# A change to a kernel

A Trainium2 kernel in raw Bass. Each change is traced through the code before it is run; then its result is given, and at the end why.

## The inputs

The reference program's inputs, by name, type and shape:

~~~text
x: float32 [8, 256, 256]
ctx_1024: float32 [8, 77, 256]
mask_BxSxS2_ik0: int32 [8, 256, 77]
mask_Bx1xSxS2_ff0: float32 [8, 1, 256, 77]
L0_attn_Wq: float32 [256, 1024]
L0_attn_Wk: float32 [256, 1024]
L0_attn_Wv: float32 [256, 1024]
L0_attn_Wo: float32 [1024, 256]
L0_xattn_Wq: float32 [256, 256]
L0_xattn_bq: float32 [256]
L0_xattn_Wk: float32 [256, 256]
L0_xattn_bk: float32 [256]
L0_xattn_Wv: float32 [256, 256]
L0_xattn_bv: float32 [256]
L0_xattn_Wo: float32 [256, 256]
L0_xattn_bo: float32 [256]
L0_ffn_router_w: float32 [8, 256]
L0_ffn_W1: float32 [8, 256, 1024]
L0_ffn_b1: float32 [8, 1024]
L0_ffn_W2: float32 [8, 1024, 256]
L0_ffn_b2: float32 [8, 256]
L1_attn_W_in: float32 [1024, 256]
L1_attn_conv_w: float32 [512, 1, 4]
L1_attn_conv_b: float32 [512]
L1_attn_W_g: float32 [1024, 512]
L1_attn_b_g: float32 [1024]
L1_attn_forget_base: float32 [512]
L1_attn_W_out: float32 [256, 512]
L1_xattn_w_q: float32 [256, 256]
L1_xattn_b_q: float32 [256]
L1_xattn_w_k: float32 [256, 256]
L1_xattn_b_k: float32 [256]
L1_xattn_w_v: float32 [256, 256]
L1_xattn_b_v: float32 [256]
L1_xattn_w_o: float32 [256, 256]
L1_xattn_b_o: float32 [256]
L1_ffn_w1: float32 [1024, 256]
L1_ffn_b1: float32 [1024]
L1_ffn_w2: float32 [256, 1024]
L1_ffn_b2: float32 [256]
~~~

## The kernel

This version passes the check below. Parts that the changes do not touch are left out, as marked.

~~~python
from contextlib import ExitStack
import numpy as np
import concourse.bass as bass
from concourse import mybir
F32 = mybir.dt.float32
F16 = mybir.dt.float16
BF16 = mybir.dt.bfloat16
I32 = mybir.dt.int32
ALU = mybir.AluOpType
ACT = mybir.ActivationFunctionType
AX = mybir.AxisListType
P = 128
BATCH, SEQ, DIM = 8, 256, 256
# ... lines 14 to 21 left out
class Ring:
    def __init__(self, steps, first, last, ahead):
        self.steps, self.first, self.last, self.ahead = steps, first, last, ahead
# ... lines 25 to 51 left out
        if first(b) and kind in self.ahead:
# ... lines 53 to 60 left out
    def wait_read(self, engine, free, steps, b):
# ... lines 62 to 65 left out
        for bank, uses in last.items():
            engine.wait_ge(free[bank], uses + 1)
# ... lines 68 to 74 left out
class Norm:
    def __init__(self, ctx, nc, tag, half):
        def sb(name, shape):
            return ctx.enter_context(nc.sbuf_tensor(f"{tag}_{name}", shape, F32))
        def sem(name):
            return ctx.enter_context(nc.semaphore(f"{tag}_{name}"))
# ... lines 81 to 101 left out
    def apply(self, dve, b, t, out):
        dve.wait_ge(self.rstd_ready, b * TPB + t + 1)
        dve.tensor_scalar(out, self.res[:, t], self.mv[:, t, 0:1], self.rstd[:, t],
                          ALU.subtract, ALU.mult).then_inc(self.ln_done, 1)
def first(b):
    return isinstance(b, int) and b == 0
# ... lines 108 to 111 left out
PSCALE = 4096.0
# ... lines 113 to 133 left out
def window_attention(nc, x_dram, xt_dram, wqkv_dram, wo_dram, rope_dram, ident, half, X, next_loads):
    with ExitStack() as ctx:
        def sb(name, shape, dt=F32):
            return ctx.enter_context(nc.sbuf_tensor("wa_" + name, shape, dt))
        def sem(name):
            sems.append(nc.alloc_semaphore("wa_" + name))
            return sems[-1]
        sems = []
        wh = sb("wh", [P, KT_, QKV], F16)
        wl = sb("wl", [P, KT_, QKV], F16)
        wo = sb("wo", [P, HEADS * HD // P, DIM])
        woh = sb("woh", [P, HEADS * HD // P, DIM], F16)
        wol = sb("wol", [P, HEADS * HD // P, DIM], F16)
# ... lines 147 to 149 left out
        xh = sb("xh", [P, 2, KT_, SEQ], F16)
        xl = sb("xl", [P, 2, KT_, SEQ], F16)
# ... lines 152 to 154 left out
        vh = [sb(f"vh{k}", [P, TPB, HEADS, HD + 1], F16) for k in range(2)]
        vl = [sb(f"vl{k}", [P, TPB, HEADS, HD + 1], F16) for k in range(2)]
        probs = [sb(f"probs{k}", [P, 2, SEQ]) for k in range(4)]
        minus_top = sb("minus_top", [P, 2, GH, 2])
        pth = [sb(f"pth{k}", [P, 2 * SEQ], F16) for k in range(4)]
        ptl = [sb(f"ptl{k}", [P, 2 * SEQ], F16) for k in range(4)]
        inv = sb("inv", [P, 2, TPB, 2])
        heads_out = sb("heads_out", [P, TPB, HEADS, HD])
        ht_high = [sb(f"ht_high{k}", [P, HEADS // 2, SEQ], F16) for k in range(2)]
        ht_low = [sb(f"ht_low{k}", [P, HEADS // 2, SEQ], F16) for k in range(2)]
# ... lines 165 to 167 left out
        t_bank = [ctx.enter_context(nc.psum_tensor(f"wa_turned{k}", [P, 512], F32)) for k in range(2)]
# ... lines 169 to 195 left out
        probs_high = sem("probs_high")
        probs_low = sem("probs_low")
# ... lines 198 to 234 left out
        def _(pool):
            identity(pool, ident, consts, 1).then_inc(consts, 1)
# ... lines 237 to 273 left out
        def _(act):
            def split_w(c):
                act.wait_ge(w_loaded[c], 16)
                act.activation(wh[:, :, c * 512:(c + 1) * 512], w_stage(c), ACT.Copy, scale=SCALE).then_inc(w_high, 1)
            def split_x(b, par):
                act.wait_ge(x_loaded[par], 8 * (b - par) + 16)
                act.activation(xh[:, par], x_stage[:, par], ACT.Copy, scale=SCALE).then_inc(x_high, 1)
            def exponential(b, g, i):
# ... lines 282 to 286 left out
                for t in range(TPB):
                    ins = act.activation(probs[2 * (u % 2) + t][:, h, t * WINDOW:t * WINDOW + SPAN],
# ... lines 289 to 291 left out
            def probs_to_high(b, u):
                for h in range(2):
# ... lines 294 to 297 left out
                    act.activation(spans(pth[k][:]), spans(t_bank[h][:]), ACT.Copy, scale=PSCALE).then_inc(probs_high, 1)
            def value(b, par, i, n):
                t, c = divmod(i, 2)
                act.wait_ge(misc_full, n + 1)
                act.activation(vh[par][:, t, 8 * c:8 * c + 8, 0:HD], m_bank[:].rearrange("p (h d) -> p h d", h=8),
                               ACT.Copy, scale=1.0 / SCALE).then_inc(v_high, 1)
            def heads(b, par, i, n):
                act.wait_ge(misc_full, n + 1)
                act.activation(ht_high[par][:, 2 * i:2 * i + 2], m_bank[:].rearrange("p (h q) -> p h q", h=2),
                               ACT.Copy, scale=SCALE).then_inc(heads_high, 1)
            def batch(b, par, before=True, after=True, splits=True):
                for g in range(GROUPS):
# ... lines 310 to 322 left out
                    if first(b) and g == 0:
                        act.wait_ge(wo_loaded, 16)
                        act.activation(woh[:], wo[:], ACT.Copy, scale=SCALE).then_inc(wo_high, 1)
# ... lines 326 to 344 left out
        def _(dve):
            def split_w(c):
                cols = slice(c * 512, (c + 1) * 512)
                dve.wait_ge(w_high, c + 1)
                dve.scalar_tensor_tensor(out=wl[:, :, cols], in0=w_stage(c), scalar=SCALE,
                                         in1=wh[:, :, cols], op0=ALU.mult, op1=ALU.subtract).then_inc(w_low, 1)
            def split_x(b, par):
                dve.wait_ge(x_high, b + 1)
                dve.scalar_tensor_tensor(out=xl[:, par], in0=x_stage[:, par], scalar=SCALE,
                                         in1=xh[:, par], op0=ALU.mult, op1=ALU.subtract).then_inc(x_low, 1)
# ... lines 355 to 367 left out
            def value_low(b, par, i, n):
                t, c = divmod(i, 2)
                dve.wait_ge(v_high, b * 4 + i + 1)
                dve.scalar_tensor_tensor(out=vl[par][:, t, 8 * c:8 * c + 8, 0:HD],
                                         in0=m_bank[:].rearrange("p (h d) -> p h d", h=8), scalar=1.0 / SCALE,
                                         in1=vh[par][:, t, 8 * c:8 * c + 8, 0:HD], op0=ALU.mult,
                                         op1=ALU.subtract).then_inc(misc_free, 1)
# ... lines 375 to 382 left out
            def heads_low(b, par, i):
                dve.wait_ge(heads_high, b * 4 + i + 1)
                dve.scalar_tensor_tensor(out=ht_low[par][:, 2 * i:2 * i + 2], in0=m_bank[:].rearrange("p (h q) -> p h q", h=2),
                                         scalar=SCALE, in1=ht_high[par][:, 2 * i:2 * i + 2], op0=ALU.mult,
                                         op1=ALU.subtract).then_inc(misc_free, 1)
# ... lines 388 to 401 left out
            def probs_rest(b, u):
                for h in range(2):
                    k = 2 * (u % 2) + h
                    dve.wait_ge(probs_high, b * 16 + 2 * u + h + 1)
                    dve.scalar_tensor_tensor(out=spans(ptl[k][:]), in0=spans(t_bank[h][:]), scalar=PSCALE,
                                             in1=spans(pth[k][:]), op0=ALU.mult, op1=ALU.subtract).then_inc(probs_low, 1)
            def batch(b, par, before=True, after=True, splits=True):
                for g in range(GROUPS):
# ... lines 410 to 420 left out
                    probs_rest(b, 2 * g)
# ... lines 422 to 426 left out
                    probs_rest(b, 2 * g + 1)
# ... lines 428 to 435 left out
                    if first(b) and g == 0:
                        dve.wait_ge(wo_high, 1)
                        dve.scalar_tensor_tensor(out=wol[:], in0=wo[:], scalar=SCALE, in1=woh[:], op0=ALU.mult,
                                                 op1=ALU.subtract).then_inc(wo_low, 1)
# ... lines 440 to 444 left out
            for k in range(4):
                dve.memset(probs[k][:], 0.0)
                dve.memset(pth[k][:], 0.0)
                ins = dve.memset(ptl[k][:], 0.0)
# ... lines 449 to 479 left out
        def _(pe):
# ... lines 481 to 519 left out
            def heads(b, i, n):
                misc(n)
                pe.wait_ge(normed, b * 8 + 2 * i + 2)
                for j in range(2):
                    for t in range(TPB):
                        pair = 2 * i + j
                        ins = pe.transpose(m_bank[:, (2 * j + t) * P:(2 * j + t + 1) * P],
                                           heads_out[:, t, 2 * pair:2 * pair + 2].rearrange("p h d -> p (h d)"), ident[:])
# ... lines 528 to 538 left out
            def score(b, par, g):
# ... lines 540 to 547 left out
                for i in range(GH):
                    pe.matmul(s_bank[i][:, 0:2 * SPAN], ident_bf[:], band[:].rearrange("p t s -> p (t s)"),
                              start=True, stop=False, skip_group_check=True)
                for part in range(2):
                    for t in range(TPB):
                        for i in range(GH):
                            rows = slice(FREQS * i, FREQS * (i + 1))
                            ins = pe.matmul(s_bank[i][:, t * SPAN:(t + 1) * SPAN], q[rows, g, part, t * P:(t + 1) * P],
                                            k[rows, g, part, t * WINDOW:t * WINDOW + SPAN], start=False,
                                            stop=(part == 1 and t == TPB - 1), skip_group_check=True)
                ins.then_inc(scores, 1)
            def turn_probs(b, u):
                for h in range(2):
                    pe.wait_ge(exped, GH * (GROUPS * b + u // 2) + 2 * (u % 2) + h + 1)
                    if not (first(b) and u == 0):
                        pe.wait_ge(probs_low, b * 16 + 2 * u + h - 1)
                    for j in range(2):
                        for t in range(TPB):
                            ins = pe.transpose(t_bank[h][:, j * SEQ + t * P:j * SEQ + (t + 1) * P],
                                               probs[2 * (u % 2) + t][:, h, j * P:(j + 1) * P], ident[:])
                    ins.then_inc(probs_t, 1)
            def weigh(b, u, par):
                pe.wait_ge(probs_low, b * 16 + 2 * u + 2)
# ... lines 571 to 574 left out
                for t in range(TPB):
                    for h in range(2):
                        k = 2 * (u % 2) + h
                        n = 0
                        for j in range(2):
                            q = slice(j * SEQ + t * P, j * SEQ + (t + 1) * P)
                            for a, v in ((pth[k], vh[par]), (pth[k], vl[par]), (ptl[k], vh[par])):
# ... lines 582 to 631 left out
CTX = 77
CH, CD = 16, 16
UH = 4
HALF = UH * CD
UNITS = TPB * CH // UH
PAIRS = UNITS // 2
# ... lines 638 to 650 left out
    first=[("key", 0), ("value", 0), ("tokens", 0), ("query", 0)],
# ... lines 652 to 654 left out
class CrossWeights:
    def __init__(self, ctx, nc, tag, additive):
        self.tag, self.additive = tag, additive
        def sb(name, shape, dt=F32):
            return ctx.enter_context(nc.sbuf_tensor(f"{tag}_{name}", shape, dt))
# ... lines 660 to 662 left out
        self.mask = sb("mask", [P, TILES, CTX], F32 if additive else I32)
# ... lines 664 to 667 left out
def cross_attention(nc, weights, ctx_dram, ident, half, X, next_loads=None, table=None):
    tag, additive = weights.tag, weights.additive
    w, bias, rows, mask = weights.w, weights.bias, weights.rows, weights.mask
    with ExitStack() as ctx:
        def sb(name, shape, dt=F32):
            return ctx.enter_context(nc.sbuf_tensor(f"{tag}_{name}", shape, dt))
        def sem(name):
            sems.append(nc.alloc_semaphore(f"{tag}_{name}"))
            return sems[-1]
        sems = []
        context = [sb(f"context{k}", [P, KT_, CTX]) for k in range(2)]
# ... lines 679 to 684 stand in the diff
        km = [sb(f"km{k}", [P, KT_, CH // KT_, CTX]) for k in range(2)]
        v = sb("v", [P, CH, CD])
        vh = [sb(f"vh{k}", [P, CH, CD + 1], F16) for k in range(2)]
        vl = [sb(f"vl{k}", [P, CH, CD + 1], F16) for k in range(2)]
        z = [sb(f"z{k}", [P, 2 * UH, CTX]) for k in range(2)]
        top = sb("top", [P, 2, 2 * UH])
        probs = [sb(f"probs{k}", [P, UH, CTX]) for k in range(2)]
        pth = [sb(f"pth{k}", [P, UH * P], F16) for k in range(2)]
        ptl = [sb(f"ptl{k}", [P, UH * P], F16) for k in range(2)]
        inv = sb("inv", [P, TPB, CH])
        o = sb("o", [P, TPB, CH, CD])
# ... lines 696 to 699 left out
        t_bank = [ctx.enter_context(nc.psum_tensor(f"{tag}_turned{k}", [P, 512], F32)) for k in range(2)]
# ... lines 701 to 706 left out
        ones = sem("ones")
        full = [sem("full0"), sem("full1")]
        free = [sem("free0"), sem("free1")]
        key_masked = sem("key_masked")
        v_high = sem("v_high")
        v_low = sem("v_low")
        token_sum = sem("token_sum")
        scores = sem("scores")
        masked = sem("masked")
        maxed = sem("maxed")
        shift = sem("shift")
# ... lines 718 to 727 stand in the diff
            bank, uses = CA.place(kind, i, b)
            engine.wait_ge(full[bank], uses + 1)
        def both(batch):
            def run(engine):
                batch(0, 0, before=False)
                with engine.Fori(0, BATCH // 2 - 1) as i:
                    batch(2 * i + 1, 1)
                    batch(2 * i + 2, 0)
                batch(BATCH - 1, 1, after=False)
            return run
        block_scope = ExitStack()
        block = block_scope.enter_context(nc.Block())
        @block.sync
        def _(sp):
            def load_context(b, par):
                sp.dma_start(context[par][:], ctx_dram[:, :, bass.ds(b * CTX, CTX)]).then_inc(context_loaded[par], 16)
# ... lines 744 to 764 left out
        def _(pool):
# ... lines 766 to 776 left out
            def mask_keys(b, par, g):
                wait_read(pool, [("key", 0)], b)
                pool.tensor_tensor(km[par][:, g], kb[:, g].unsqueeze(1).broadcast_to((P, CH // KT_, CTX)),
                                   head_of[:].unsqueeze(2).broadcast_to((P, CH // KT_, CTX)), ALU.mult).then_inc(key_masked, 1)
            def subtract(b, c):
                pool.wait_ge(maxed, b * PAIRS + c // 2 + 1)
                k = c // 2 % 2
                heads = slice(UH * (c % 2), UH * (c % 2 + 1))
                pool.tensor_tensor(z[k][:, heads], z[k][:, heads], top[:, k, heads].unsqueeze(2).broadcast_to((P, UH, CTX)),
                                   ALU.subtract).then_inc(shift, 1)
# ... lines 787 to 791 left out
            def batch(b, par, before=True, after=True):
                for c in range(UNITS):
                    if c < UNITS - 2:
                        subtract(b, c + 2)
                    elif after:
                        subtract(b + 1, c + 2 - UNITS)
# ... lines 798 to 807 left out
            subtract(0, 0)
            subtract(0, 1)
# ... lines 810 to 812 left out
        def _(act):
            act.wait_ge(weights.loaded, 64)
            def step(b, par, kind, i, bank, uses):
# ... lines 816 to 819 left out
                if kind == "tokens":
                    ins = act.activation(xt[par][:], src[:].rearrange("p (g q) -> p g q", g=KT_), ACT.Copy)
# ... lines 822 to 824 left out
                elif kind == "key":
                    if not first(b):
                        act.wait_ge(key_masked, b * KT_)
                    for g in range(KT_):
                        ins = act.activation(kb[:, g], src[:, g * CTX:(g + 1) * CTX], ACT.Identity, bias=bias[:, 1, g:g + 1])
                elif kind == "heads":
                    ins = act.activation(ot[:, i], src[:, 0:DIM].rearrange("p (g q) -> p g q", g=KT_), ACT.Copy)
                ins.then_inc(free[bank], 1)
            def value_high(b, par):
                wait_read(act, [("value", 0)], b)
                act.activation(vh[par][0:CTX, :, 0:CD], v[0:CTX], ACT.Copy, scale=SCALE).then_inc(v_high, 1)
            def power(b, c):
                k = c % 2
                act.wait_ge(shift, b * UNITS + c + 1)
                if not (first(b) and c < 2):
                    act.wait_ge(probs_t, b * UNITS + c - 1)
                act.activation(probs[k][:], z[c // 2 % 2][:, UH * k:UH * (k + 1)], ACT.Exp, scale=1.0 if additive else CD ** -0.5).then_inc(exped, 1)
            def batch(b, par, before=True, after=True):
                for c in range(UNITS):
                    k = c % 2
                    act.wait_ge(probs_t, b * UNITS + c + 1)
                    if not (first(b) and c < 2):
                        act.wait_ge(weighted, b * UNITS + c - 1)
                    act.activation(pth[k][0:CTX], t_bank[k][0:CTX], ACT.Copy, scale=PSCALE).then_inc(probs_high, 1)
                    if c < UNITS - 1:
                        power(b, c + 1)
                    elif after:
                        power(b + 1, 0)
# ... lines 853 to 858 stand in the diff
            for kind, i, bank, uses in CA.prologue():
                step(0, 0, kind, i, bank, uses)
            value_high(0, 0)
            power(0, 0)
            both(batch)(act)
            for kind, i, bank, uses in CA.epilogue():
# ... lines 865 to 870 stand in the diff
            ins.then_inc(ones, 1)
            dve.wait_ge(weights.loaded, 64)
            def value(b, par, bank, uses):
                dve.wait_ge(full[bank], uses + 1)
                if not first(b):
                    dve.wait_ge(v_low, b)
                dve.tensor_tensor(v[0:CTX], shared[bank][0:CTX, 0:DIM].rearrange("p (h d) -> p h d", h=CH),
                                  rows[0:CTX, 0].rearrange("p (h d) -> p h d", h=CH), ALU.add).then_inc(free[bank], 1)
            def value_low(b, par):
                dve.wait_ge(v_high, b + 1)
                dve.scalar_tensor_tensor(out=vl[par][0:CTX, :, 0:CD], in0=v[0:CTX], scalar=SCALE,
                                         in1=vh[par][0:CTX, :, 0:CD], op0=ALU.mult, op1=ALU.subtract).then_inc(v_low, 1)
            def mask_scores(b, c):
                k = c // 2 % 2
                dve.wait_ge(scores, b * PAIRS + c // 2 + 1)
                if not (first(b) and c < 4):
                    dve.wait_ge(exped, b * UNITS + c - 2)
                s = s_banks[:, :, 0:CTX]
                m = at(mask if additive else limit, b * TPB + c // (UNITS // TPB)).unsqueeze(1).broadcast_to((P, 2 * UH, CTX))
                if additive:
                    ins = dve.scalar_tensor_tensor(out=z[k][:], in0=s, scalar=CD ** -0.5, in1=m, op0=ALU.mult, op1=ALU.add)
                else:
                    ins = dve.tensor_tensor(z[k][:], s, m, ALU.min)
                ins.then_inc(masked, 1)
            def take_maximum(b, c):
                k = c // 2 % 2
# ... lines 897 to 906 stand in the diff
                dve.reciprocal(inv[:, t], o_bank[t][:, :, CD:CD + 1].squeeze(2)).then_inc(inverted, 1)
                dve.wait_ge(inverted, b * TPB + t + 1)
                if not first(b):
                    wait_read(dve, [("heads", t)], b - 1)
                dve.tensor_tensor(o[:, t], o_bank[t][:, :, 0:CD], inv[:, t].unsqueeze(2).broadcast_to((P, CH, CD)),
                                  ALU.mult).then_inc(normed, 1)
            def residual(b, t, bank, uses):
                dve.wait_ge(full[bank], uses + 1)
                dve.wait_ge(token_sum, b * TPB + t + 1)
                dve.tensor_tensor(norm.res[:, t], shared[bank][:, 0:DIM], xb[:, t], ALU.add).then_inc(free[bank], 1)
                dve.wait_ge(free[bank], uses + 1)
                norm.statistics(dve, b, t)
            def batch(b, par, before=True, after=True):
                for c in range(UNITS):
                    two_on = (b, c + 2) if c < UNITS - 2 else (b + 1, c + 2 - UNITS) if after else None
                    if two_on and c % 2 == 0:
                        mask_scores(*two_on)
                        take_maximum(*two_on)
                    if c == 5:
                        normalise(b, 0)
# ... lines 927 to 933 stand in the diff
                        if kind == "mix":
                            residual(b + CA.serves(kind, i), i, bank, uses)
                    if c == 5 and before:
                        norm.apply(dve, b - 1, 1, at(X, (b - 1) * TPB + 1))
                    if c == 3 and after:
                        value_low(b + 1, 1 - par)
            for kind, i, bank, uses in CA.prologue():
                if kind == "value":
                    value(0, 0, bank, uses)
            value_low(0, 0)
            if not additive:
# ... lines 945 to 958 left out
        def _(pe):
            def step(b, par, kind, i, bank, uses):
# ... lines 961 to 963 left out
                if kind == "tokens":
                    pe.wait_ge(staged[par], 8 * (b - par) + 16)
                    for g in range(KT_):
                        for t in range(TPB):
                            ins = pe.transpose(dst[:, g * SEQ + t * P:g * SEQ + (t + 1) * P],
                                               xs[par][:, t, g * P:(g + 1) * P], ident[:])
# ... lines 970 to 975 left out
                elif kind == "key":
                    pe.wait_ge(context_loaded[par], 8 * (b - par) + 16)
                    for g in range(KT_):
                        for k in range(KT_):
                            ins = pe.matmul(dst[:, g * CTX:(g + 1) * CTX], w[:, 1, k, g * P:(g + 1) * P],
                                            context[par][:, k], start=(k == 0), stop=(k == KT_ - 1))
                elif kind == "value":
                    for k in range(KT_):
                        ins = pe.matmul(dst[0:CTX, 0:DIM], context[par][:, k], w[:, 2, k],
                                        start=(k == 0), stop=(k == KT_ - 1))
                elif kind == "heads":
                    pe.wait_ge(normed, b * TPB + i + 1)
                    for g in range(KT_):
                        ins = pe.transpose(dst[:, g * P:(g + 1) * P],
                                           o[:, i, g * 8:(g + 1) * 8].rearrange("p h d -> p (h d)"), ident[:])
# ... lines 991 to 995 left out
            def score_pair(b, c, par):
                t, part = divmod(c, UNITS // TPB)
                g = part // 2
                if c == 0:
                    wait_read(pe, [("query", 0)], b)
                    pe.wait_ge(key_masked, (b + 1) * KT_)
                if not (first(b) and c == 0):
                    pe.wait_ge(masked, b * PAIRS + c // 2)
                for k in range(2):
                    rows = slice(HALF * k, HALF * (k + 1))
                    ins = pe.matmul(s_banks[:, UH * k:UH * (k + 1), 0:CTX], q[par][rows, g, t * P:(t + 1) * P],
                                    km[par][rows, g, UH * k:UH * (k + 1)], start=True, stop=True)
                ins.then_inc(scores, 1)
            def turn_probs(b, c):
# ... lines 1010 to 1022 stand in the diff
                    pe.wait_ge(normed, b * TPB + t - 1)
                for h in range(UH):
                    head = UH * (c % (UNITS // TPB)) + h
                    cols = slice(h * P, (h + 1) * P)
                    for n, (a, x) in enumerate(((pth[k], vh[par]), (pth[k], vl[par]), (ptl[k], vh[par]))):
                        ins = pe.matmul(o_bank[t][:, head, 0:CD + 1], a[0:CTX, cols], x[0:CTX, head],
                                        start=(n == 0), stop=(n == 2))
                ins.then_inc(weighted, 1)
            def batch(b, par, before=True, after=True):
                for c in range(UNITS):
                    turn_probs(b, c)
                    for kind, i, bank, uses in CA.slot(c, b):
                        d = CA.serves(kind, i)
                        step(b + d, (par + d) % 2, kind, i, bank, uses)
                    if c > 0:
# ... lines 1038 to 1043 stand in the diff
                        score_pair(b + 1, c - 5, 1 - par)
            pe.wait_ge(weights.loaded, 64)
            for kind, i, bank, uses in CA.prologue():
                step(0, 0, kind, i, bank, uses)
            score_pair(0, 0, 0)
            score_pair(0, 2, 0)
            both(batch)(pe)
            weigh(BATCH - 1, UNITS - 1, 1)
            for kind, i, bank, uses in CA.epilogue():
                step(BATCH - 1, 1, kind, i, bank, uses)
        block_scope.close()
        nc.clear_and_free_semaphores(sems)
# ... lines 1056 to 1072 left out
HSCALE = 16.0
CHUNKS = 4
class Slots:
# ... lines 1076 to 1088 left out
    def wait_filled(self, engine):
        engine.wait_ge(self.zeroed, 16 * FILLS)
def route(nc, router_dram, slots, ident, X, slot, starts, ahead_of_experts, binary):
    with ExitStack() as ctx:
        binary.hold(ctx, nc)
        def sb(name, shape, dt=F32):
            return ctx.enter_context(nc.sbuf_tensor("rt_" + name, shape, dt))
        def sem(name):
            return ctx.enter_context(nc.semaphore("rt_" + name))
        router = sb("router", [P, KT_, EXPERTS])
        before = sb("before", [P, P])
        after = sb("after", [P, P])
        before_bf = sb("before_bf", [P, P], BF16)
        ones_bf = sb("ones_bf", [P, P], BF16)
        ones = sb("ones", [P, TILES])
# ... lines 1104 to 1108 left out
        router_h = sb("router_h", [P, KT_, EXPERTS], F16)
        router_l = sb("router_l", [P, KT_, EXPERTS], F16)
        xh = [sb(f"xh{k}", [P, KT_, 2 * P], F16) for k in range(2)]
        xl = [sb(f"xl{k}", [P, KT_, 2 * P], F16) for k in range(2)]
# ... lines 1113 to 1192 left out
        def _(pool):
# ... lines 1194 to 1203 left out
            pool.memset(ones[:], 1.0).then_inc(consts, 1)
# ... lines 1205 to 1220 left out
        def _(act):
            act.wait_ge(router_loaded, 16)
            act.activation(router_h[:], router[:], ACT.Copy, scale=SCALE).then_inc(router_high, 1)
            for j in range(TILES // 2):
# ... lines 1225 to 1227 left out
                act.activation(xh[j % 2][:], x_bank[j % 2][:], ACT.Copy, scale=SCALE).then_inc(x_high, 1)
            act.wait_ge(gap_ready, 1)
            act.activation(power[:], gap[:], ACT.Exp, scale=UNSCALE).then_inc(power_ready, 1)
            for n in range(4):
                act.wait_ge(keys_turned, n + 1)
                act.activation(keys[:, n * 512:(n + 1) * 512], k_bank[:, n * 512:(n + 1) * 512], ACT.Copy).then_inc(keys_ready, 1)
# ... lines 1234 to 1249 left out
        def _(dve):
# ... lines 1251 to 1259 left out
            dve.scalar_tensor_tensor(out=router_l[:], in0=router[:], scalar=SCALE, in1=router_h[:],
                                     op0=ALU.mult, op1=ALU.subtract).then_inc(router_low, 1)
            for j in range(TILES // 2):
                dve.wait_ge(x_high, j + 1)
                dve.scalar_tensor_tensor(out=xl[j % 2][:], in0=x_bank[j % 2][:], scalar=SCALE, in1=xh[j % 2][:],
                                         op0=ALU.mult, op1=ALU.subtract).then_inc(x_low, 1)
# ... lines 1266 to 1269 left out
            dve.tensor_tensor(gap[:], l, wide(best[:]), ALU.subtract).then_inc(gap_ready, 1)
# ... lines 1271 to 1283 left out
            then(dve.tensor_tensor(offset_bf[:, SIGNED], offset_bf[:, SIGNED], half_bf[:, SIGNED], ALU.subtract))
# ... lines 1285 to 1301 left out
            then(dve.tensor_tensor(own_gap[:], keys[:].rearrange("p (t q) -> p t q", q=P),
                                   key[:].unsqueeze(2).broadcast_to((P, TILES, P)), ALU.subtract))
# ... lines 1304 to 1323 left out
            then(dve.tensor_tensor_scan(upto[:], ones[:], total, 0.0, ALU.mult, ALU.add))
            then(dve.tensor_tensor(place[:], r_bank[:, 48:50].rearrange("p a e -> p (a e)"), upto[:], ALU.add))
            then(dve.scalar_tensor_tensor(out=place[:], in0=place[:], scalar=float(BASE), in1=total, op0=ALU.add, op1=ALU.subtract))
# ... lines 1327 to 1334 left out
        def _(pe):
            for j in range(TILES // 2):
                if j >= 2:
                    pe.wait_ge(x_low, j - 1)
                for t in range(2):
                    for g in range(KT_):
                        ins = pe.transpose(x_bank[j % 2][:, g, t * P:(t + 1) * P], X[:, 2 * j + t, g * P:(g + 1) * P], ident[:])
# ... lines 1342 to 1346 left out
            for j in range(TILES):
                ins = pe.transpose(k_bank[:, j * P:(j + 1) * P], key[:, j:j + 1].broadcast_to((P, P)), ident[:])
# ... lines 1349 to 1352 left out
            pe.matmul(r_bank[:, 0:TILES].rearrange("p t e -> p (t e)"), ones_bf[:], offset_bf[:].rearrange("p t e -> p (t e)"),
                      start=True, stop=False, skip_group_check=True)
            def row(j, table, share):
                for i in range(TILES):
                    if i != j:
                        ins = pe.matmul(r_bank[:, i], table[:, i * P:(i + 1) * P], share[:, j],
                                        start=False, stop=False, skip_group_check=True)
# ... lines 1360 to 1370 left out
            for j in range(TILES):
                for n, table in enumerate((own_before, own_after)):
                    ins = pe.matmul(r_bank[:, j], table[:, j], onehot_bf[:, j], start=False,
                                    stop=(j == TILES - 1 and n == 1), skip_group_check=True)
# ... lines 1375 to 1379 left out
def experts(nc, router_dram, w1_dram, w2_dram, bias_dram, slots, slot, ident, X, next_loads, gates, binary):
    with ExitStack() as ctx:
        def sb(name, shape, dt=F32):
            return ctx.enter_context(nc.sbuf_tensor("ex_" + name, shape, dt))
        def sem(name):
            return ctx.enter_context(nc.semaphore("ex_" + name))
# ... lines 1386 to 1388 left out
        w1h = [sb(f"w1h{k}", [P, KT_, FF], F16) for k in range(2)]
        w1l = [sb(f"w1l{k}", [P, KT_, FF], F16) for k in range(2)]
        w2h = [sb(f"w2h{k}", [P, FT, DIM], F16) for k in range(2)]
        w2l = [sb(f"w2l{k}", [P, FT, DIM], F16) for k in range(2)]
# ... lines 1393 to 1406 left out
        def wait_weights(engine, n, k):
            engine.wait_ge(w_loaded[k], 16 * (n - k) + 32)
# ... lines 1409 to 1412 left out
        def split1(dve, n, k, c):
            dve.tensor_scalar(w1h[k][:, :, cols(c)], stage1[k][:, :, cols(c)], SCALE, None, ALU.mult).then_inc(w1_high, 1)
            dve.wait_ge(w1_high, n * CHUNKS + c + 1)
            dve.scalar_tensor_tensor(out=w1l[k][:, :, cols(c)], in0=stage1[k][:, :, cols(c)], scalar=SCALE, in1=w1h[k][:, :, cols(c)],
                                     op0=ALU.mult, op1=ALU.subtract).then_inc(w1_low, 1)
        def high2(act, n, k, c):
            act.activation(w2h[k][:, tiles(c)], stage2[k][:, tiles(c)], ACT.Copy, scale=SCALE).then_inc(w2_high, 1)
        def take_bias(act, n, k):
            act.activation(bias[k][:], at(biases, n), ACT.Copy)
            act.activation(bias_h[k][:], at(biases, n)[:, 0:FT], ACT.Copy, scale=HSCALE).then_inc(bias_ready, 1)
        def low2(dve, n, k, c):
            dve.wait_ge(w2_high, n * CHUNKS + c + 1)
            dve.scalar_tensor_tensor(out=w2l[k][:, tiles(c)], in0=stage2[k][:, tiles(c)], scalar=SCALE, in1=w2h[k][:, tiles(c)],
                                     op0=ALU.mult, op1=ALU.subtract).then_inc(w2_low, 1)
# ... lines 1427 to 1448 left out
        route(nc, router_dram, slots, ident, X, slot, starts,
              {"sync": first_loads, "vector": first_split, "scalar": first_high2}, binary)
        xe = sb("xe", [ROWS, RT, DIM])
        xh = sb("xh", [P, KT_, UNIT], F16)
        xl = sb("xl", [P, KT_, UNIT], F16)
        h = [sb(f"h{m}", [P, UNIT]) for m in range(FT)]
        hh = [sb(f"hh{m}", [P, UNIT], F16) for m in range(FT)]
        hl = [sb(f"hl{m}", [P, UNIT], F16) for m in range(FT)]
# ... lines 1457 to 1477 left out
        def all_units(engine, unit):
            unit(0, 0, 0)
            with engine.Fori(0, SIDE // 2) as i:
                unit(2 * i + 1, 1, 2 * i + 1)
                unit(2 * i + 2, 0, 2 * i + 2)
            end = engine.value_load(starts[0:1, 0:1], min_val=SIDE + 1, max_val=END)
            with engine.Fori(SIDE, end) as u:
# ... lines 1485 to 1525 left out
        def _(act):
            def split_x(u):
                act.wait_ge(x_turned, u + 1)
                act.activation(xh[:], x_turn, ACT.Copy, scale=SCALE).then_inc(x_high, 1)
            def unit(u, k, n, prepare=True):
# ... lines 1531 to 1535 left out
                for m in range(FT):
                    act.wait_ge(up, u * FT + m + 1)
                    act.activation(hh[m][:], u_bank[m % 4][:, 0:UNIT], ACT.Relu, scale=UNSCALE * HSCALE, bias=bias_h[k][:, m:m + 1])
                    act.activation(h[m][:], u_bank[m % 4][:, 0:UNIT], ACT.Relu, scale=UNSCALE, bias=bias[k][:, m:m + 1]).then_inc(h_ready, 1)
# ... lines 1540 to 1542 left out
                for g in range(KT_):
                    act.wait_ge(down, u * KT_ + g + 1)
                    act.activation(yt[:, g], d_bank[g][:, 0:UNIT], ACT.Identity, scale=1.0 / (SCALE * HSCALE),
# ... lines 1546 to 1550 left out
        def _(dve):
            def split_x(u):
                dve.wait_ge(x_high, u + 1)
                dve.scalar_tensor_tensor(out=xl[:], in0=x_turn, scalar=SCALE, in1=xh[:],
                                         op0=ALU.mult, op1=ALU.subtract).then_inc(x_low, 1)
# ... lines 1556 to 1559 left out
            def unit(u, k, n, prepare=True):
                for m in range(FT):
                    dve.wait_ge(h_ready, u * FT + m + 1)
                    dve.scalar_tensor_tensor(out=hl[m][:], in0=h[m][:], scalar=HSCALE, in1=hh[m][:],
                                             op0=ALU.mult, op1=ALU.subtract).then_inc(h_low, 1)
# ... lines 1565 to 1578 left out
        def _(pe):
            def turn_x(u):
# ... lines 1581 to 1583 left out
                for g in range(KT_):
                    for t in range(RT):
                        ins = pe.transpose(turned[:, g, t * ROWS:(t + 1) * ROWS], xe[:, t, g * P:(g + 1) * P], ident[0:ROWS, 0:ROWS])
                ins.then_inc(x_turned, 1)
            def turn_y(u):
                pe.wait_ge(yt_ready, u * KT_ + 2)
                pe.wait_ge(x_low, u + 2)
                for t in range(RT):
                    for g in range(KT_):
                        ins = pe.transpose(turned[0:ROWS, t // 2, (t % 2) * DIM + g * P:(t % 2) * DIM + (g + 1) * P],
                                           yt[:, g, t * ROWS:(t + 1) * ROWS], ident[:])
# ... lines 1595 to 1636 left out
class Gates:
    def __init__(self, ctx, nc):
        def sb(name, shape):
            return ctx.enter_context(nc.sbuf_tensor("re_" + name, shape, F32))
        def sem(name):
            return ctx.enter_context(nc.semaphore("re_" + name))
# ... lines 1643 to 1687 left out
def recurrence(nc, gates, slots, slot, ident, half, X, next_loads):
    with ExitStack() as ctx:
        def sb(name, shape, dt=F32):
            return ctx.enter_context(nc.sbuf_tensor("re_" + name, shape, dt))
        def sem(name):
            return ctx.enter_context(nc.semaphore("re_" + name))
        w_gh = sb("w_gh", [P, HT, 2 * HID], F16)
        w_gl = sb("w_gl", [P, HT, 2 * HID], F16)
# ... lines 1696 to 1705 left out
        convh = [sb(f"convh{k}", [P, HT, SEQ], F16) for k in range(2)]
        convl = [sb(f"convl{k}", [P, HT, SEQ], F16) for k in range(2)]
# ... lines 1708 to 1754 left out
        def both(batch):
            def run(engine):
                batch(0, 0, before=False)
                with engine.Fori(0, BATCH // 2 - 2) as i:
# ... lines 1759 to 1820 left out
        def _(act):
            act.wait_ge(consts, 1)
            for j in range(HT):
                act.activation(w_gh[:, j], w_g[:, j], ACT.Copy, scale=SCALE).then_inc(g_high, 1)
            def tokens(b):
                act.wait_ge(x_turned, b + 1)
                act.activation(xt[:], x_bank[:], ACT.Copy).then_inc(x_ready, 1)
            def conv_input(b):
                if not first(b):
                    act.wait_ge(conved, b * TAPS * HT)
                for p in range(2):
                    act.wait_ge(in_done, 4 * b + p + 1)
                    act.activation(padded[:, 2 * p:2 * p + 2, TAPS - 1:], i_bank[p][:], ACT.Copy).then_inc(in_read, 1)
            def high(b, par, p):
                act.wait_ge(conved, b * TAPS * HT + TAPS * 2 * (p + 1))
                act.activation(convh[par][:, 2 * p:2 * p + 2], conv[par][:, 2 * p:2 * p + 2], ACT.Copy,
                               scale=HSCALE).then_inc(conv_high, 1)
            def keep(b, p):
                act.wait_ge(chain, 4 * b + 2 * p + 1)
                act.activation(alpha[p][:], d[p][:], ACT.Copy, scale=-1.0, bias=1.0).then_inc(alpha_ready, 1)
# ... lines 1841 to 1846 left out
            def tile(b, m):
# ... lines 1848 to 1851 left out
                act.activation(tf[:, k], g_bank[m][:, 0], ACT.Tanh, scale=GSCALE, bias=half_bias[:, 0, m:m + 1]).then_inc(tf_done, 1)
                if not first(b):
                    act.wait_ge(scaled_ready, 2 * b + p - 1)
                act.activation(ti[p][:, k], g_bank[m][:, 1], ACT.Tanh, scale=GSCALE, bias=half_bias[:, 1, m:m + 1]).then_inc(ti_done, 1)
# ... lines 1856 to 1858 left out
                act.activation(T[p][:, k], tf[:, k], ACT.Tanh, scale=rate[:, m:m + 1], bias=rate[:, m:m + 1])
                act.activation(E[p][:, k], tf[:, k], ACT.Exp, scale=minus_twice[:, m:m + 1],
                               bias=minus_twice[:, m:m + 1]).then_inc(T_done, 1)
            def root(b, p):
                act.wait_ge(chain, 4 * b + 2 * p + 2)
                act.activation(beta[p][:], nb[p][:], ACT.Sqrt, scale=-0.25, bias=tiny[:]).then_inc(beta_ready, 1)
# ... lines 1865 to 1894 left out
        def _(dve):
# ... lines 1896 to 1933 left out
            def low(b, par, p):
                dve.wait_ge(conv_high, 2 * b + p + 1)
                dve.scalar_tensor_tensor(out=convl[par][:, 2 * p:2 * p + 2], in0=conv[par][:, 2 * p:2 * p + 2], scalar=HSCALE,
                                         in1=convh[par][:, 2 * p:2 * p + 2], op0=ALU.mult, op1=ALU.subtract).then_inc(conv_low, 1)
# ... lines 1938 to 1981 left out
            for j in range(HT):
                dve.wait_ge(g_high, j + 1)
                dve.scalar_tensor_tensor(out=w_gl[:, j], in0=w_g[:, j], scalar=SCALE, in1=w_gh[:, j],
                                         op0=ALU.mult, op1=ALU.subtract).then_inc(g_low, 1)
# ... lines 1986 to 1996 left out
        def _(pe):
            pe.wait_ge(gates.w_loaded, 48)
            def turn(b, par):
# ... lines 2000 to 2002 left out
                for g in range(KT_):
                    for t in range(TPB):
                        ins = pe.transpose(x_bank[:, g, t * P:(t + 1) * P], xs[par][:, t, g * P:(g + 1) * P], ident[:])
# ... lines 2006 to 2054 left out
class BinaryWeights:
    def __init__(self, ctx, nc):
        def sb(name, shape, dt=F32):
            return ctx.enter_context(nc.sbuf_tensor("bf_" + name, shape, dt))
        self.sign1 = sb("sign1", [P, KT_, FF], F16)
        self.sign2 = sb("sign2", [P, FT, DIM], F16)
# ... lines 2061 to 2064 left out
        def sem(name):
            return ctx.enter_context(nc.semaphore("bf_" + name))
# ... lines 2067 to 2072 left out
    def hold(self, ctx, nc):
        self.w1 = ctx.enter_context(nc.sbuf_tensor("bf_w1", [P, KT_, FF], F32))
        self.w2 = ctx.enter_context(nc.sbuf_tensor("bf_w2", [P, FT, DIM], F32))
        self.ones = ctx.enter_context(nc.sbuf_tensor("bf_ones", [P, P], F32))
    def make_ones(self, pool):
        pool.memset(self.ones[:], 1.0).then_inc(self.ones_ready, 1)
# ... lines 2079 to 2084 left out
    def add_sizes(self, pe, bank):
        pe.wait_ge(self.ones_ready, 1)
        pe.wait_ge(self.sized, 1)
        for m in range(FT):
            for g in range(KT_):
                ins = pe.matmul(bank[:, m:m + 1], self.w1[:, g, m * P:(m + 1) * P], self.ones[:, 0:1],
# ... lines 2091 to 2093 left out
        for m in range(FT):
            ins = pe.matmul(bank[:, 512:512 + DIM], self.ones[:], self.w2[:, m], start=(m == 0), stop=(m == FT - 1))
# ... lines 2096 to 2104 left out
def binary_ffn(nc, weights, ident, half, X, out):
    with ExitStack() as ctx:
        def sb(name, shape, dt=F32):
            return ctx.enter_context(nc.sbuf_tensor("bf_" + name, shape, dt))
        def sem(name):
            return ctx.enter_context(nc.semaphore("bf_" + name))
# ... lines 2111 to 2114 left out
        xh = [sb(f"xh{k}", [P, KT_, SEQ], F16) for k in range(2)]
        xl = [sb(f"xl{k}", [P, KT_, SEQ], F16) for k in range(2)]
        h = sb("h", [P, FT, SEQ])
        hh = [sb(f"hh{k}", [P, FT, SEQ], F16) for k in range(2)]
        hl = [sb(f"hl{k}", [P, FT, SEQ], F16) for k in range(2)]
# ... lines 2120 to 2138 left out
        def all_batches(batch):
            def run(engine):
                batch(0, 0)
                batch(1, 1)
                with engine.Fori(1, BATCH // 2 - 1) as i:
# ... lines 2144 to 2191 left out
        def _(act):
            def tokens(b, par):
# ... lines 2194 to 2196 left out
                act.activation(xh[par][:], x_bank[:], ACT.Copy, scale=SCALE).then_inc(x_high, 1)
            def hidden(b, s):
# ... lines 2199 to 2201 left out
                for k in range(2):
                    m = 2 * s + k
                    ins = act.activation(h[:, m], u_bank[s][:, k], ACT.Gelu, scale=alpha1[:, m:m + 1], bias=b1[:, m:m + 1])
                ins.then_inc(h_ready, 1)
            def high(b, par, s):
# ... lines 2207 to 2209 left out
                act.activation(hh[par][:, 2 * s:2 * s + 2], h[:, 2 * s:2 * s + 2], ACT.Copy, scale=HSCALE).then_inc(h_high, 1)
# ... lines 2211 to 2226 left out
        def _(dve):
            def tokens_low(b, par):
                dve.wait_ge(x_high, b + 1)
                dve.scalar_tensor_tensor(out=xl[par][:], in0=x_bank[:], scalar=SCALE, in1=xh[par][:],
                                         op0=ALU.mult, op1=ALU.subtract).then_inc(x_low, 1)
            def low(b, par, s):
                dve.wait_ge(h_high, 4 * b + s + 1)
                t = slice(2 * s, 2 * s + 2)
                dve.scalar_tensor_tensor(out=hl[par][:, t], in0=h[:, t], scalar=HSCALE, in1=hh[par][:, t],
                                         op0=ALU.mult, op1=ALU.subtract).then_inc(h_low, 1)
# ... lines 2237 to 2269 left out
        def _(pe):
            def turn(b, par):
# ... lines 2272 to 2274 left out
                for g in range(KT_):
                    for t in range(TPB):
                        ins = pe.transpose(x_bank[:, g, t * P:(t + 1) * P], xs[par][:, t, g * P:(g + 1) * P], ident[:])
# ... lines 2278 to 2314 left out
def build(nc, ins, out):
    with ExitStack() as ctx:
        X = ctx.enter_context(nc.sbuf_tensor("tokens", [P, TILES, DIM], F32))
        ident = ctx.enter_context(nc.sbuf_tensor("ident", [P, P], F32))
# ... lines 2319 to 2322 left out
        with ExitStack() as only:
            cross0 = CrossWeights(only, nc, "ca0", additive=False)
            window_attention(nc, ins["x"], ins["xt"], ins["wqkv"], ins["wo0"], ins["rope"], ident, half, X,
                             loads(cross0, "xw0", "xb0", "xr0", "mask0"))
            slots.hold(only, nc)
            cross_attention(nc, cross0, ins["context"], ident, half, X, table=slots)
# ... lines 2329 to 2335 left out
        experts(nc, ins["router"], ins["ew1"], ins["ew2"], ins["eb"], slots, slot, ident, X, ahead_loads, gates, binary)
        cross1 = CrossWeights(ctx, nc, "ca1", additive=True)
        recurrence(nc, gates, slots, slot, ident, half, X, loads(cross1, "xw1", "xb1", "xr1", "mask1"))
        cross_attention(nc, cross1, ins["context"], ident, half, X)
        binary_ffn(nc, binary, ident, half, X, out)
def kernel(**inputs):
# ... lines 2342 to 2360 left out
    arrays = {
# ... lines 2362 to 2366 left out
        "context": halves(a["ctx_1024"].reshape(BATCH * CTX, DIM).T),
        "mask0": np.ascontiguousarray(a["mask_BxSxS2_ik0"].reshape(TILES, P, CTX).transpose(1, 0, 2)),
        "mask1": np.ascontiguousarray(a["mask_Bx1xSxS2_ff0"].reshape(TILES, P, CTX).transpose(1, 0, 2)),
# ... lines 2370 to 2393 left out
    ins = {k: nc.dram_tensor("in_" + k, v.shape, mybir.dt.from_np(v.dtype), kind="ExternalInput").ap()
           for k, v in arrays.items()}
# ... lines 2396 to 2399 left out
~~~

## The check

Each version is built for the chip and then run in the instruction-level simulator with its race detector on. The run must end, and the outputs must be finite and agree with the reference within bounds. A version can fail by a data race, a semaphore race, a deadlock, NaN or inf, wrong values, a read of memory that it has not written, or a refusal by the build. The simulator fills memory that was never written with NaN and refuses most reads of bytes that still belong to an earlier tile.

## Change 1, to the kernel above

~~~diff
--- before.py
+++ after.py
@@ -679,6 +679,7 @@
         xs = [sb(f"xs{k}", [P, TPB, DIM]) for k in range(2)]
         limit = None if additive else sb("limit", [P, TILES, CTX])
         head_of = sb("head_of", [P, CH // KT_])
+        minus = sb("minus", [P, P], F16)
         xt = [sb(f"xt{k}", [P, KT_, SEQ]) for k in range(2)]
         q = [sb(f"q{k}", [P, KT_, SEQ]) for k in range(2)]
         kb = sb("kb", [P, KT_, CTX])
@@ -718,10 +719,14 @@
         exped = sem("exped")
         probs_t = sem("probs_t")
         probs_high = sem("probs_high")
-        probs_low = sem("probs_low")
+        even_low = sem("even_low")
+        rest_left = sem("rest_left")
+        odd_low = sem("odd_low")
         weighted = sem("weighted")
         inverted = sem("inverted")
         normed = sem("normed")
+        def wait_low(engine, b, c):
+            engine.wait_ge(odd_low if c % 2 else even_low, b * PAIRS + c // 2 + 1)
         def wait_read(engine, steps, b):
             CA.wait_read(engine, free, steps, b)
         def wait_full(engine, kind, i, b):
@@ -853,6 +858,9 @@
                     for kind, i, bank, uses in CA.slot(c, b):
                         d = CA.serves(kind, i)
                         step(b + d, (par + d) % 2, kind, i, bank, uses)
+                    if c % 2:
+                        act.wait_ge(rest_left, b * PAIRS + c // 2 + 1)
+                        act.activation(ptl[1][0:CTX], t_bank[1][0:CTX], ACT.Copy, scale=PSCALE).then_inc(odd_low, 1)
                     if c == 2 and after:
                         value_high(b + 1, 1 - par)
             act.wait_ge(ones, 1)
@@ -865,6 +873,7 @@
                 step(BATCH - 1, 1, kind, i, bank, uses)
         @block.vector
         def _(dve):
+            dve.tensor_scalar(minus[:], ident[:], -1.0 / PSCALE, None, ALU.mult)
             for k in range(2):
                 dve.memset(vh[k][:, :, CD:CD + 1], SCALE)
                 ins = dve.memset(vl[k][:, :, CD:CD + 1], 0.0)
@@ -897,10 +906,9 @@
                 dve.wait_ge(masked, b * PAIRS + c // 2 + 1)
                 dve.tensor_reduce(top[:, k], z[k][:], AX.X, ALU.max).then_inc(maxed, 1)
             def probs_rest(b, c):
-                k = c % 2
                 dve.wait_ge(probs_high, b * UNITS + c + 1)
-                dve.scalar_tensor_tensor(out=ptl[k][0:CTX], in0=t_bank[k][0:CTX], scalar=PSCALE, in1=pth[k][0:CTX],
-                                         op0=ALU.mult, op1=ALU.subtract).then_inc(probs_low, 1)
+                dve.scalar_tensor_tensor(out=ptl[0][0:CTX], in0=t_bank[0][0:CTX], scalar=PSCALE, in1=pth[0][0:CTX],
+                                         op0=ALU.mult, op1=ALU.subtract).then_inc(even_low, 1)
             def normalise(b, t):
                 dve.wait_ge(weighted, b * UNITS + (t + 1) * (UNITS // TPB))
                 dve.wait_ge(normed, b * TPB + t)
@@ -927,7 +935,8 @@
                     if c == 1 and before:
                         normalise(b - 1, 1)
                         norm.apply(dve, b - 1, 0, at(X, (b - 1) * TPB))
-                    probs_rest(b, c)
+                    if c % 2 == 0:
+                        probs_rest(b, c)
                     for kind, i, bank, uses in CA.slot(c, b):
                         if kind == "value":
                             value(b + 1, 1 - par, bank, uses)
@@ -1010,13 +1019,20 @@
                 k = c % 2
                 pe.wait_ge(exped, b * UNITS + c + 1)
                 if not (first(b) and c < 2):
-                    pe.wait_ge(probs_low, b * UNITS + c - 1)
+                    wait_low(pe, b, c - 2)
                 for h in range(UH):
-                    ins = pe.transpose(t_bank[k][0:CTX, h * P:(h + 1) * P], probs[k][:, h], ident[:])
+                    ins = pe.matmul(t_bank[k][0:CTX, h * P:(h + 1) * P], probs[k][:, h], ident[:], start=True,
+                                    stop=(k == 0), is_transpose=True, skip_group_check=True)
                 ins.then_inc(probs_t, 1)
+            def take_high(b, c):
+                pe.wait_ge(probs_high, b * UNITS + c + 1)
+                if first(b) and c == 1:
+                    pe.wait_ge(ones, 1)
+                pe.matmul(t_bank[1][0:CTX], minus[0:CTX, 0:CTX], pth[1][0:CTX], start=False, stop=True,
+                          skip_group_check=True).then_inc(rest_left, 1)
             def weigh(b, c, par):
                 k, t = c % 2, c // (UNITS // TPB)
-                pe.wait_ge(probs_low, b * UNITS + c + 1)
+                wait_low(pe, b, c)
                 if c == 0:
                     pe.wait_ge(v_low, b + 1)
                 if c % (UNITS // TPB) == 0 and not first(b):
@@ -1038,6 +1054,8 @@
                         weigh(b, c - 1, par)
                     elif before:
                         weigh(b - 1, UNITS - 1, 1 - par)
+                    if c % 2:
+                        take_high(b, c)
                     if c in (1, 3):
                         score_pair(b, c + 3, par)
                     if c in (5, 7) and after:
~~~

### Trace

1. The hunks, in order.
- Allocations: new SBUF `minus`, [128, 128] F16, 256 bytes per partition.
- Semaphores: `probs_low` becomes `even_low`, `rest_left` and `odd_low`, with a helper `wait_low`.
- ACT `batch`: for odd c, wait for `rest_left`, copy `t_bank[1]` times PSCALE into `ptl[1]`, increment `odd_low`.
- DVE start: `minus = ident * (-1/PSCALE)`.
- DVE `probs_rest`: only buffers 0, increments `even_low`.
- DVE `batch`: calls it for even c only.
- PE `turn_probs`: transposes written as `pe.matmul(..., start=True, stop=(k == 0), is_transpose=True)`. New `take_high` adds `minus.T @ pth[1]` into `t_bank[1]`. `weigh` uses `wait_low`.
- PE `batch`: `take_high` after `weigh` for odd c.

2. `minus`. The slice `minus[0:CTX, 0:CTX]` is [77, 77], the moving operand `pth[1][0:CTX]` is [77, 512], and the output is [77, 512] fp32. That is exactly one 2 KiB bank, both operands are F16 in SBUF at partition 0, and the output is PSUM. -1/4096 is -2^-12, a normal fp16 number, so it is exact. Its writer is DVE, the first instruction of the stream, and `ones` is incremented after the later memsets in the same stream. PE waits for `ones` at first(b), c == 1, before the first read. VectorE is strict FIFO by the engine queue notes, and the increment sits on a later DVE write. The growth of 256 bytes is small.

3. Counts of `wait_low`. PAIRS = 4 and UNITS = 8, as `subtract` and `c // 2` use them.
- b=0, c=2: `wait_low(pe, 0, 0)` asks even_low >= 1, made by c=0.
- b=0, c=3: asks odd_low >= 1, made by c=1.
- b=1, c=0: c-2 = -2, (-2)%2 = 0, (-2)//2 = -1, so even_low >= 4, which is c=6 of batch 0.
- b=1, c=1: -1 is odd, -1//2 = -1, so odd_low >= 4, which is c=7 of batch 0.
- Last weigh: b=7, c=7 asks odd_low >= 32, and 8 batches times 4 give 32.
Each semaphore has one incrementing engine: DVE for even_low, ACT for odd_low, PE for rest_left. No wait can be met by another stream's increment.

4. Is there a cycle between ACT and PE? At c=1 of batch 0, PE runs `turn_probs(0,1)` after exped >= 2, which ACT gave by `power(0,1)` in its c=0 trip. PE then runs the slot steps, then `weigh(0,0)` on even_low >= 1. DVE gives that from probs_high >= 1. Then `take_high(0,1)` waits for probs_high >= 2, made by ACT at the start of its c=1 trip. ACT next issues `power(0,2)`, its slot steps, then waits for rest_left >= 1. PE's slot steps come before `take_high` and ACT's matching steps come before its wait, so neither is reversed. At c=3 ACT's `power(4)` needs shift from pair 2. Its scores come from `score_pair(0,4)` at PE's c=1, after `take_high(0,1)`, which needs nothing of ACT's c=3. At c=7 ACT's `power(b+1, 0)` needs the next batch's pair 0. `score_pair(b+1, 0)` is issued at PE's c=5 and DVE masks it at c=6. No cycle appears.

5. Are the buffers guarded? `ptl[1]` is rewritten at c=3. ACT already waited for weighted >= b*8+2 there, which means `weigh(1)` finished. The same wait covers `pth[1]`, read by `take_high(1)`, since PE matmuls complete in order and `weigh(1)` follows it. `t_bank[1]`: ACT reads it before probs_high, PE adds only after that, ACT reads again after rest_left, and the next `turn_probs` waits for odd_low. No two engines meet in that bank. For even c the chain of ACT read, DVE read, PE write remains through even_low.

6. DVE lost the odd probs_high waits. `value_low(b+1)` at c=3 writes `vl[1-par]`, last read by `weigh(b-1,7)`. `normalise(b-1,1)` at c=1 waits for weighted >= 8b, so the write stays ordered.

7. What does `take_high` add to? Intended per column: t - pth/PSCALE, so that `ptl = (t - pth/4096) * 4096` is the rest. It has `start=False`, so each column adds only where has_written is set. For odd c the four transposes are
`for h in range(UH): ... pe.matmul(t_bank[k][0:CTX, h * P:(h + 1) * P], ..., start=True, ...)`.
The Trainium skill's page "PSUM — Partial Sum Buffer" says that a first matmul of a group clears the bits of the whole 2 KiB bank on the quadrants written, whichever bytes it writes, and leaves data alone. By hand over partitions 0-76 (quadrants 0 to 2):
- h=0: clear all, set 0:128.
- h=1: clear all, set 128:256. Bits of 0:128 are gone.
- h=2: only 256:384 set.
- h=3: only 384:512 set.
All four outputs lie in one bank, [P, 512] F32, so no clearing misses the others. The data of all four blocks stays correct, which is why `pth[1]` is correct.

8. Could anything set the bits again before `take_high`? Between lie the slot steps and `weigh(b, c-1)`, which write shared banks and `o_bank`. None writes `t_bank[1]`. ACT's read does not change bits. `skip_group_check=True` silences the group check, so a refusal there is not to be expected. The matmul over 0:512 therefore overwrites columns 0:384 with -pth/4096 and adds only in 384:512. Heads h = 0, 1, 2 of every odd unit are hit, on every schedule.

9. Consequence. In those columns ACT writes `ptl[1] = fp16(4096 * (-pth/4096))`. Both scalings are powers of two and fp32 holds them, so ptl = -pth exactly. `weigh` then sums column CD: `vh` holds SCALE, `vl` holds 0.0. The three products are S, 0 and -S, with the same terms and sizes reversed in sign. The denominator is 0.

10. `normalise` does `dve.reciprocal(inv[:, t], o_bank[t][:, :, CD:CD + 1]...)`. A zero gives inf. The next line multiplies the numerators by it. These are pth·vh + pth·vl - pth·vh, about pth·vl, possibly zero, so the product is inf or NaN. That reaches `o`, the heads and the norm. Were the sum rounded unevenly, the quotient would still be unrelated to the reference.

11. The even units: start=True and stop=True on each block, nothing accumulates afterwards, and DVE forms the rest. They are correct.

12. Weighing: orders, counts, shapes and guards close. The certain fault is the accumulation onto cleared bits at the first odd unit, c=1 of batch 0, first visible as a zero denominator in `normalise(0, 0)`. Finite wrong values rank second, should the sum not cancel exactly. A pass would need clearing limited to the written columns, against the measured rule. The forecast is inf or NaN.

Verdict before the run: it produces NaN or inf (chance of passing: 17 in 100).

### Result

The version produced NaN or inf.

~~~text
NonfiniteError: ca0_inv has 12288 nonfinite elements, 37.5%
~~~

## Trying a fix

Steps 7 and 9 found the fault. The message's 37.5% of `ca0_inv` is their three heads of four in every odd unit. A repair that keeps `take_high` as it is must leave all four blocks' bits set before it; here the transposes' `start` controls that.

~~~diff
--- before.py
+++ after.py
@@ -1022,5 +1022,5 @@
                     wait_low(pe, b, c - 2)
                 for h in range(UH):
-                    ins = pe.matmul(t_bank[k][0:CTX, h * P:(h + 1) * P], probs[k][:, h], ident[:], start=True,
+                    ins = pe.matmul(t_bank[k][0:CTX, h * P:(h + 1) * P], probs[k][:, h], ident[:], start=(k == 0 or h == 0),
                                     stop=(k == 0), is_transpose=True, skip_group_check=True)
                 ins.then_inc(probs_t, 1)
~~~

In an odd unit h=0 clears the bank's bits, and h=1 to 3 find theirs clear, overwrite and set them. `take_high` then adds over all 512 columns and leaves t - pth/4096. Even units keep their flags, and no count or allocation moves. The remaining risks are a builder or simulator rule against an fp32 transpose without `start`, or an ordering fault that the nonfinite values hid; both look small. Chance of passing: 88 in 100.

The patched version passed the check.

The run confirms that clearing the bank once per odd unit lets `take_high` add in all four blocks, and no second fault showed; the patched version was not run on a chip. The patch cures the fault, adds no wait and gives up nothing of the change; even units keep their flags.

## Why change 1 failed

The Trainium skill's PSUM page gives the deciding rule: a `first_mm` matmul clears the written bits, not the data, of its whole 2 KiB bank on the quadrants it writes. A chip would be harmed too by that measured rule, without an error (not run). Before the change nothing accumulated onto the transposes: DVE subtracted `pth` itself.

The trace in hindsight. The forecast was right. Step 7 decided it by walking h = 0 to 3 through the bank, and steps 9 and 10 carried it to the zero denominator. Recounted, these hold: odd_low ends at 8 × 4 = 32; the wait at c=3 is b*8+2; `normalise(b-1, 1)` waits for 8b. `normalise(0, 0)` waits for weighted >= 4. Step 8's claim that the slot steps write other banks rests partly on left-out lines, as do the slot steps in step 4. The result settles nonfinite against the finite values ranked second in step 12, since `ca0_inv` itself is nonfinite; the message does not say whether inf or NaN. The patched version, which changes only the `start` flag, passed, so the new semaphores, `minus` and the wait order hold in the simulator.

To carry over. When a matmul with start=False is added onto PSUM filled by several earlier matmuls or fp32 transposes, check which columns still have their written bits after the last start=True in that bank and quadrant. Data that was read correctly before the addition proves nothing about those bits.
